# Attention phase: softmax-sum and reciprocal transfers merged, score and row-maximum matmuls split into 32-column tiles, and the chunk schedule rebalanced across engines

A Trainium2 kernel in raw Bass, reviewed for correctness before it was run.

## The reference

~~~python
import numpy as np
import jax
import jax.numpy as jnp
def _softmax(x, axis=-1):
    return jax.nn.softmax(x, axis=axis)
def _gelu(x):
    return jax.nn.gelu(x, approximate=True)
def _silu(x):
    return jax.nn.silu(x)
def _sigmoid(x):
    return jax.nn.sigmoid(x)
def _layernorm(x, axis=-1, eps=1e-05):
    m = jnp.mean(x, axis=axis, keepdims=True)
    v = jnp.var(x, axis=axis, keepdims=True)
    return (x - m) / jnp.sqrt(v + eps)
def _scatter_add(tgt, idx, src, axis=0):
    return tgt.at[idx].add(src)
def _segment_sum(src, seg, n):
    return jax.ops.segment_sum(src, seg, n)
kernel_name = 'mk_prb_d1_jaxref_r4_046dae'
def setup_inputs(seed: int=0):
    np.random.seed(seed)
    _w = jnp.asarray
    def _L0_attn_setup():
        import jax, jax.numpy as jnp
        import numpy as np
        D_MODEL = 1024
        N_HEADS = 32
        HEAD_DIM = D_MODEL // N_HEADS
        CLIP_QKV = 8.0
        ALIBI_BIAS_MAX = 8.0
        LN_EPS = 1e-05
        def _alibi_slopes(n_heads: int, bias_max: float) -> jnp.ndarray:
            next_pow2 = 2 ** int(np.ceil(np.log2(n_heads)))
            m = np.arange(1, next_pow2 + 1, dtype=np.float32) * (bias_max / next_pow2)
            slopes = 1.0 / np.power(2.0, m)
            if next_pow2 != n_heads:
                slopes = np.concatenate([slopes[1::2], slopes[::2]])[:n_heads]
            return jnp.asarray(slopes)
        def _layer_norm(x, w, b):
            mu = jnp.mean(x, axis=-1, keepdims=True)
            var = jnp.mean(jnp.square(x - mu), axis=-1, keepdims=True)
            return (x - mu) * jax.lax.rsqrt(var + LN_EPS) * w + b
        key = jax.random.key(seed)
        ks = jax.random.split(key, 3)
        B, S = (1, 512)
        hidden_states = jax.random.normal(ks[0], (B, S, D_MODEL), dtype=jnp.float32)
        Wqkv = jax.random.normal(ks[1], (3 * D_MODEL, D_MODEL), dtype=jnp.float32) * 0.02
        Wout = jax.random.normal(ks[2], (D_MODEL, D_MODEL), dtype=jnp.float32) * 0.02
        return {'hidden_states': hidden_states, 'Wqkv': Wqkv, 'q_ln_w': jnp.ones((D_MODEL,), jnp.float32), 'q_ln_b': jnp.zeros((D_MODEL,), jnp.float32), 'k_ln_w': jnp.ones((D_MODEL,), jnp.float32), 'k_ln_b': jnp.zeros((D_MODEL,), jnp.float32), 'Wout': Wout}
    _L0_attn_in = _L0_attn_setup()
    def _L0_ffn_setup():
        import jax, jax.numpy as jnp
        import numpy as np
        def binarize_weight(W):
            alpha = jnp.mean(jnp.abs(W), axis=tuple(range(1, W.ndim)), keepdims=True)
            return alpha * jnp.sign(W)
        key = jax.random.key(seed)
        k1, k2, k3 = jax.random.split(key, 3)
        B, S, D_IN, D_OUT = (4, 512, 1024, 1024)
        x = jax.random.normal(k1, (B, S, D_IN), dtype=jnp.float32)
        weight_real = jax.random.normal(k2, (D_OUT, D_IN), dtype=jnp.float32)
        bias = jax.random.normal(k3, (D_OUT,), dtype=jnp.float32)
        return {'x': x, 'weight_real': weight_real, 'bias': bias}
    _L0_ffn_in = _L0_ffn_setup()
    _d = {'L0_attn_hidden_states': _L0_attn_in['hidden_states'], 'L0_attn_Wqkv': _L0_attn_in['Wqkv'], 'L0_attn_q_ln_w': _L0_attn_in['q_ln_w'], 'L0_attn_q_ln_b': _L0_attn_in['q_ln_b'], 'L0_attn_k_ln_w': _L0_attn_in['k_ln_w'], 'L0_attn_k_ln_b': _L0_attn_in['k_ln_b'], 'L0_attn_Wout': _L0_attn_in['Wout'], 'L0_ffn_weight_real': _L0_ffn_in['weight_real'], 'L0_ffn_bias': _L0_ffn_in['bias']}
    _x0 = _d['L0_attn_hidden_states']
    _d['L0_attn_hidden_states'] = jax.random.normal(jax.random.fold_in(jax.random.key(seed), 1), (2, 1024, 1024), dtype=_x0.dtype)
    del _x0
    return _d
def reference(L0_attn_hidden_states, L0_attn_Wqkv, L0_attn_q_ln_w, L0_attn_q_ln_b, L0_attn_k_ln_w, L0_attn_k_ln_b, L0_attn_Wout, L0_ffn_weight_real, L0_ffn_bias):
    def _L0_attn_ref(hidden_states, Wqkv, q_ln_w, q_ln_b, k_ln_w, k_ln_b, Wout):
        import jax, jax.numpy as jnp
        import numpy as np
        D_MODEL = 1024
        N_HEADS = 32
        HEAD_DIM = D_MODEL // N_HEADS
        CLIP_QKV = 8.0
        ALIBI_BIAS_MAX = 8.0
        LN_EPS = 1e-05
        def _alibi_slopes(n_heads: int, bias_max: float) -> jnp.ndarray:
            next_pow2 = 2 ** int(np.ceil(np.log2(n_heads)))
            m = np.arange(1, next_pow2 + 1, dtype=np.float32) * (bias_max / next_pow2)
            slopes = 1.0 / np.power(2.0, m)
            if next_pow2 != n_heads:
                slopes = np.concatenate([slopes[1::2], slopes[::2]])[:n_heads]
            return jnp.asarray(slopes)
        def _layer_norm(x, w, b):
            mu = jnp.mean(x, axis=-1, keepdims=True)
            var = jnp.mean(jnp.square(x - mu), axis=-1, keepdims=True)
            return (x - mu) * jax.lax.rsqrt(var + LN_EPS) * w + b
        B, S, _ = hidden_states.shape
        qkv = jnp.einsum('bsd,ed->bse', hidden_states, Wqkv)
        qkv = jnp.clip(qkv, -CLIP_QKV, CLIP_QKV)
        q, k, v = jnp.split(qkv, [D_MODEL, 2 * D_MODEL], axis=-1)
        q = _layer_norm(q, q_ln_w, q_ln_b)
        k = _layer_norm(k, k_ln_w, k_ln_b)
        q = q.reshape(B, S, N_HEADS, HEAD_DIM)
        k = k.reshape(B, S, N_HEADS, HEAD_DIM)
        v = v.reshape(B, S, N_HEADS, HEAD_DIM)
        scale = HEAD_DIM ** (-0.5)
        scores = jnp.einsum('bqhd,bkhd->bhqk', q, k) * scale
        slopes = _alibi_slopes(N_HEADS, ALIBI_BIAS_MAX)
        pos = jnp.arange(S)
        rel = (pos[None, :] - pos[:, None]).astype(jnp.float32)
        scores = scores + slopes[None, :, None, None] * rel[None, None]
        causal = pos[None, :] <= pos[:, None]
        scores = jnp.where(causal[None, None], scores, jnp.float32(-1e+30))
        probs = jax.nn.softmax(scores, axis=-1)
        out = jnp.einsum('bhqk,bkhd->bqhd', probs, v).reshape(B, S, D_MODEL)
        return jnp.einsum('bsd,ed->bse', out, Wout)
    def _L0_ffn_ref(x, weight_real, bias):
        import jax, jax.numpy as jnp
        import numpy as np
        def binarize_weight(W):
            alpha = jnp.mean(jnp.abs(W), axis=tuple(range(1, W.ndim)), keepdims=True)
            return alpha * jnp.sign(W)
        W = binarize_weight(weight_real)
        return jnp.einsum('bsi,oi->bso', x, W) + bias
    x = L0_attn_hidden_states
    xn = _layernorm(x, axis=-1)
    x = x + _L0_attn_ref(xn, L0_attn_Wqkv, L0_attn_q_ln_w, L0_attn_q_ln_b, L0_attn_k_ln_w, L0_attn_k_ln_b, L0_attn_Wout) + _L0_ffn_ref(xn, L0_ffn_weight_real, L0_ffn_bias)
    return x
_drawn_inputs = setup_inputs
def setup_inputs(seed=0):
    import zlib
    import numpy as np
    out = dict(_drawn_inputs(seed))
    spreads = {'L0_attn_q_ln_w': (1.0, 0.6),
     'L0_attn_q_ln_b': (0.0, 0.8),
     'L0_attn_k_ln_w': (1.0, 0.6),
     'L0_attn_k_ln_b': (0.0, 0.8)}
    factors = {'L0_attn_Wqkv': 8.0, 'L0_attn_Wout': 8.0}
    for name, (base, spread) in spreads.items():
        noise = np.random.default_rng([zlib.crc32(name.encode()), seed]).standard_normal(out[name].shape)
        drawn = base * np.exp(spread * noise) if base else spread * noise
        out[name] = jnp.asarray(drawn.astype(out[name].dtype))
    for name, factor in factors.items():
        out[name] = (out[name] * factor).astype(out[name].dtype)
    return out
~~~

## The kernel before

This version passed the check below.

Parts that the change does not touch are left out, as marked.

~~~python
from contextlib import ExitStack
import concourse.bass as bass
from concourse import mybir
F32, F16, BF16, U16 = mybir.dt.float32, mybir.dt.float16, mybir.dt.bfloat16, mybir.dt.uint16
ALU = mybir.AluOpType
ACT = mybir.ActivationFunctionType
AX = mybir.AxisListType.X
P = 128
BATCH, SEQ, DM = 2, 1024, 1024
HEADS, DH = 32, 32
TOK = BATCH * SEQ
NT = TOK // P
KT = DM // P
QT = SEQ // P
HALF = 512
LN_EPS = 1e-5
CLIP = 8.0
SX = 256.0
SW = 256.0
GH = 4
NG = HEADS // GH
GROUPS = BATCH * NG
RING = 2
# ... lines 24 to 29 left out
def tile_loop(eng, step):
    step(0, 0, 0, first=True)
    with eng.Fori(0, NT // 2 - 1) as it:
        step(it * 2 + 1, 1, it)
        step(it * 2 + 2, 0, it + 1)
    step(NT - 1, 1, NT // 2 - 1)
def staggered_loop(eng, step):
    for t in range(2):
        step(t, t, 0, t)
    with eng.Fori(1, NT // 2 - 1) as it:
        for p in range(2):
            step(it * 2 + p, p, it, None)
    for t in range(NT - 2, NT):
        step(t, t % 2, t // 2, t)
def build_program(nc, x, wqkv_t, wout_t, wffn_t, ffn_bias, q_w, q_b, k_w, k_b,
                  ident_h, ident_b, mask_nat, mask_tr, q_fill, k_fill, k_extra, out):
    q_scr = nc.dram_tensor("q_scr", [HEADS, 2 * DH, TOK], F16, kind="Internal").ap()
    k_scr = nc.dram_tensor("k_scr", [HEADS, 2 * DH, TOK], F16, kind="Internal").ap()
    v_scr = nc.dram_tensor("v_scr", [NT, P, HEADS * DH], F32, kind="Internal").ap()
    s_scr = nc.dram_tensor("s_scr", [2 * GROUPS, GH, HALF], F32, kind="Internal").ap()
    r_scr = nc.dram_tensor("r_scr", [2 * GROUPS, GH, HALF], F32, kind="Internal").ap()
    base_scr = nc.dram_tensor("base_scr", [NT, P, DM], F32, kind="Internal").ap()
    ctx = ExitStack()
    with ctx:
        WORDS = 52864
        arena = ctx.enter_context(nc.sbuf_tensor("arena", [P, WORDS], F32))
        small = ctx.enter_context(nc.sbuf_tensor("small", [P, 288], F32))
        def f32(at, n):
            return arena[:, at:at + n]
        def f16(at, n):
            return arena[:, at:at + n // 2].bitcast(F16)
        at = 0
        idh = f16(at, P); at += P // 2
        idb = arena[:, at:at + P // 2].bitcast(BF16); at += P // 2
        mnat = arena[:, at:at + HALF // 2].bitcast(BF16); at += HALF // 2
        mtr = arena[:, at:at + P // 2].bitcast(BF16); at += P // 2
        ones = f32(at, P); at += P
        START = at
# ... lines 68 to 72 left out
        wf = [f32(START + KT * TOK + KT * DM + j * DM, DM) for j in range(KT)]
        stage = [f32(at + s * HALF, HALF) for s in range(2)]; at += 2 * HALF
        asum = [f32(at, DM)]; at += DM
        xc = [f32(at + s * DM, DM) for s in range(2)]; at += 2 * DM
# ... lines 77 to 96 left out
        STACKS = 3
# ... lines 98 to 100 left out
        PSLOTS = 4
        PW = GH * HALF
# ... lines 103 to 134 left out
        ps = ctx.enter_context(nc.psum_tensor("ps", [P, 8, HALF], F32))
        def banks(b, n):
            return ps[:, b:b + n, :].rearrange("p b n -> p (b n)")
        def bank16(b):
            return ps[:, b, :].bitcast(F16)
        def sem(name):
            return ctx.enter_context(nc.semaphore(name))
        const_ld = sem("const_ld")
        bc_ld = sem("bc_ld")
        bias_ld = sem("bias_ld")
        wf_ld = [sem(f"wf_ld{j}") for j in range(KT)]
        x_ld = [sem(f"x_ld{s}") for s in range(2)]
        w_ld = [sem(f"w_ld{s}") for s in range(2)]
        base_st = [sem(f"base_st{s}") for s in range(2)]
        t_st = [sem(f"t_st{s}") for s in range(2)]
        v_st = [sem(f"v_st{s}") for s in range(2)]
        v_ld = [sem(f"v_ld{s}") for s in range(2)]
        stack_ld = [sem(f"stack_ld{s}") for s in range(STACKS)]
        fill_ld = sem("fill_ld")
        rowa_ld = sem("rowa_ld")
        rowb_ld = sem("rowb_ld")
        s_st = sem("s_st")
        s_ld = sem("s_ld")
        r_st = sem("r_st")
        r_ld = sem("r_ld")
        base_ld = [sem(f"base_ld{s}") for s in range(2)]
        out_st = [sem(f"out_st{s}") for s in range(2)]
        setup = sem("setup")
        ones_set = sem("ones_set")
        alpha_set = sem("alpha_set")
        nb_part = sem("nb_part")
        w_hi = sem("w_hi")
        w_lo = sem("w_lo")
        sign_done = sem("sign_done")
        abs_done = sem("abs_done")
        asump_done = sem("asump_done")
        asumv_done = sem("asumv_done")
# ... lines 172 to 210 left out
        F, Q, K, V, WO = range(5)
        LNQ = {Q: "q", K: "k"}
        PIECES = []
        for j in range(GH):
            PIECES += [(j, [(0, 0, P, 0), (1, 0, 2 * P, P)]), (j, [(2, 0, 3 * P, 0)]), (j, [(3, 0, 4 * P, 0)])]
        NA = len(PIECES)
        for j in range(GH):
            PIECES += [(j, [(i, 0, HALF, 0)]) for i in range(4, QT)]
            PIECES += [(j, [(4, HALF, P, 0), (5, HALF, 2 * P, P)]), (j, [(6, HALF, 3 * P, 0)]),
                       (j, [(7, HALF, 4 * P, 0)])]
        ROWB, ROWA = 2, NA + 3
        ITEMS = len(PIECES) + 2
        RB = 3
        NATB, TRB, O_BANK, S_BANK = (4, 5, 6), (7, 0, 1), 2, 3
        CHUNKS = [(0, t) for t in range(QT // 2)] + [(1, t) for t in range(QT)]
        NC = len(CHUNKS)
        QB_END = (QT // 2 - 1, NC - 1)
        def span(c):
            qb, t = CHUNKS[c]
            at = max(0, P * t - HALF * qb)
            return qb, t, at, HALF - at
        NATS = [3, 4, 3, 2, 5, 5, 3, 4, 4, 4, 3, 2]
        assert sum(NATS) == ITEMS
        PV_AFTER = {(0, 3): [-2], (2, 1): [-1], (3, 0): [0], (4, 2): [1], (5, 2): [2], (6, 2): [3],
                    (7, 1): [4], (7, 3): [5], (8, 3): [6], (9, 3): [7, 8], (11, 0): [9]}
        def due(c, j):
            return sum(NATS[:c]) + NATS[c] * (j + 1) // GH
        ADDED = (1, 2, 4, 6)
        DIRECT = [qb == 0 or t not in ADDED for qb, t in CHUNKS]
        ADDS = len(ADDED) - 1
        def adds_for(k):
            n, c = k // NC, k % NC
            return 0 if DIRECT[c] else ADDS * n + max(1, ADDED.index(CHUNKS[c][1]))
        V_FIRST = NT - 4
        def use(s, pos):
            return ITEMS * s + pos - (1 if s or pos > ROWB else 0)
        def piece_at(pos):
            return PIECES[pos - (pos > ROWB) - (pos > ROWA)]
        def due_in_v(t, k):
            return (ITEMS * ((t - V_FIRST) * (KT - 1) + k + 1)) // ((NT - V_FIRST) * (KT - 1))
        def blk_no(n, qb):
            return 2 * n + qb
        def need(eng, s, v):
            if v > 0:
                eng.wait_ge(s, v)
        SCALE = float(DH) ** -0.5
        LOADS = 7
        def load_part(eng, n, part):
# ... lines 259 to 262 left out
            if part == 0:
                dst, src = ks[s][0:DH], hk[0:DH]
            elif part == 1:
                dst, src = ks[s][DH:3 * DH], hk
            elif part == 2:
                dst, src = ks[s][3 * DH:3 * DH + 3], k_extra[h0:h0 + GH].rearrange("j r t -> r j t")
            else:
                a, again = (part - 3) // 2, (part - 3) % 2
# ... lines 271 to 273 left out
                else:
                    dst, src = qs[s][0:2 * DH, a], hq[:, :, cols]
            eng.dma_start(dst, src).then_inc(stack_ld[s], 16)
        def stack_loaded(n):
            return 16 * LOADS * (n // STACKS + 1)
# ... lines 279 to 285 left out
        def _(sp):
# ... lines 287 to 300 left out
            for dst, src in ((idh, ident_h), (idb.bitcast(U16), ident_b), (mnat.bitcast(U16), mask_nat),
                             (mtr.bitcast(U16), mask_tr)):
                sp.dma_start(dst, src).then_inc(const_ld, 16)
            for j in range(KT):
                sp.dma_start(wf[j], wffn_t[j * P:(j + 1) * P, :]).then_inc(wf_ld[j], 16)
                if j == KT // 2 - 1:
                    load_x(2, 0, 1)
            for t in range(2):
                load_w(Q, t, t, 0)
            for dst, src in ((ln_w["q"], q_w), (ln_b["q"], q_b), (ln_w["k"], k_w), (ln_b["k"], k_b)):
                sp.dma_start(dst, src.partition_broadcast(P)).then_inc(bc_ld, 16)
            load_w(Q, 2, 0, 1)
            load_x(3, 1, 1)
# ... lines 314 to 324 left out
                with sp.Fori(0, NT // 2) as j:
                    for p in range(2):
                        load_w(blk, j * 2 + p, p, j)
            def store_v(t, p):
                sp.wait_ge(mm_out, ready(t + NT * V))
                sp.dma_start(v_scr[bass.ds(t, 1), :, :].rearrange("o p n -> p (o n)"),
                             vst[p]).then_inc(v_st[p], 16)
            def row_a_in(n):
                sp.wait_ge(nat_out, use(n, ROWA) + 1 + RB)
                sp.dma_start(qs[n % STACKS][P - 1:P, 0], row_a[n % 2][0:16, :]).then_inc(rowa_ld, 16)
            def row_b_in(n):
                sp.wait_ge(nat_out, (use(n + 1, ROWB) if n < GROUPS - 1 else use(GROUPS, 0)) + 1 + RB)
                sp.dma_start(qs[n % STACKS][P - 1:P, 1], row_b[n % 2][0:16, :]).then_inc(rowb_ld, 16)
            def sums_out(m):
                sp.wait_ge(s_out, m + 1)
                sp.dma_start(s_scr[m], os_sb[m % 2][0:P:DH, 1, :]).then_inc(s_st, 16)
                sp.wait_ge(s_st, 16 * (m + 1))
                need(sp, rec_done, m - 1)
                sp.dma_start(rin[m % 2], s_scr[m].rearrange("j (a q) -> (j a) q", q=16)).then_inc(s_ld, 16)
            def recips_in(m):
                sp.wait_ge(rec_done, m + 1)
                sp.dma_start(r_scr[m].rearrange("j (a q) -> (j a) q", q=16), rout[m % 2]).then_inc(r_st, 16)
                sp.wait_ge(r_st, 16 * (m + 1))
                need(sp, on_done, m - 1)
                for j in range(GH):
                    sp.dma_start(rb[m % 2][j * DH:(j + 1) * DH, :], r_scr[m, j].partition_broadcast(DH))\
                      .then_inc(r_ld, 16)
            def load_base(t, p):
                need(sp, c_out, t - 1)
                sp.dma_start(basec[p], base_scr[t]).then_inc(base_ld[p], 16)
                sp.dma_start(xres[p], x[t * P:(t + 1) * P, :]).then_inc(base_ld[p], 16)
            def store_out(t, p):
                sp.wait_ge(c_out, t + 1)
                sp.dma_start(out[t * P:(t + 1) * P, :], outc[p]).then_inc(out_st[p], 16)
            for t in range(2):
                load_w(WO, t, t, 0)
            for s in range(2):
                sp.wait_ge(t_st[s], stored(NT))
            for s in range(STACKS):
                sp.dma_start(qs[s][3 * DH:P].rearrange("p a j t -> p (a j t)"), q_fill).then_inc(fill_ld, 16)
                sp.dma_start(ks[s][3 * DH:P].rearrange("p j t -> p (j t)"), k_fill).then_inc(fill_ld, 16)
            sp.wait_ge(fill_ld, 16 * 2 * STACKS)
            for n in range(STACKS):
# ... lines 368 to 376 left out
            for n in range(2):
                for s in range(2):
                    sp.wait_ge(v_st[s], stored(QT // 2))
                load_vg(sp, n)
            for n in range(GROUPS):
                row_b_in(n)
                if n > 0:
# ... lines 384 to 388 left out
                recips_in(blk_no(n, 0))
            sp.wait_ge(st_done, NC * GH * (GROUPS - 2))
            for t in range(2):
                load_base(t, t)
            sp.wait_ge(st_done, NC * GH * (GROUPS - 1))
            sp.dma_start(bias, ffn_bias.partition_broadcast(P)).then_inc(bias_ld, 16)
            sums_out(blk_no(GROUPS - 1, 1))
            recips_in(blk_no(GROUPS - 1, 1))
# ... lines 397 to 404 left out
        def _(pool):
            for s in (rstd_done, lo_done):
                pool.sem_inc(s, RING)
            for col, value in ((expo, -0.5), (eps_x, LN_EPS), (eps_qk, LN_EPS * (SX * SW) ** 2),
                               (plus_sx, SX), (minus_sx, -SX)):
                nc.gpsimd.memset(col, value).then_inc(setup, 1)
            pool.wait_ge(setup, 5)
            def variance_plus(g, p, eps):
                pool.wait_ge(stats, ready(g))
                nc.gpsimd.tensor_tensor(var_eps[p], mv[p][:, 1:2], eps, ALU.add).then_inc(ve_done, 1)
                pool.wait_ge(ve_done, g + 1)
            def f_step(t, p):
                variance_plus(t, p, eps_x)
                nc.gpsimd.tensor_tensor(plain[p], var_eps[p], expo, ALU.pow).then_inc(pow_done, 1)
                pool.wait_ge(pow_done, t + 1)
                pool.wait_ge(xn_done, slot_free(t))
                nc.gpsimd.tensor_tensor(minus[p], plain[p], minus_sx, ALU.mult)
                nc.gpsimd.tensor_tensor(rs[p], plain[p], plus_sx, ALU.mult).then_inc(nb_part, 1)
                pool.wait_ge(nb_part, t + 1)
                nc.gpsimd.tensor_tensor(nb[p], mv[p][:, 0:1], minus[p], ALU.mult).then_inc(rstd_done, 1)
            for t in range(2):
                f_step(t, t)
            for j in range(1, KT // 2):
                pool.wait_ge(abs_done, j + 1)
                if j > 1:
                    pool.wait_ge(asump_done, j - 1)
                nc.gpsimd.tensor_tensor(asum[0], wf[0] if j == 1 else asum[0], wf[j], ALU.add)\
                  .then_inc(asump_done, 1)
            with pool.Fori(1, NT // 2) as i:
                for p in range(2):
                    f_step(i * 2 + p, p)
            for blk in (Q, K):
                def qk_step(t, p, j, first=False):
                    g, q = t + NT * blk, t + NT * (blk - 1)
                    variance_plus(g, p, eps_qk)
                    pool.wait_ge(u_done, slot_free(q))
                    nc.gpsimd.tensor_tensor(rs[p], var_eps[p], expo, ALU.pow).then_inc(rstd_done, 1)
                    pool.wait_ge(hi_done, ready(q))
                    nc.gpsimd.tensor_tensor(qhl[p][:, :, 1, :],
                                            u[p].rearrange("p (h d) -> p h d", h=HEADS),
                                            qhl[p][:, :, 0, :], ALU.subtract).then_inc(lo_done, 1)
                tile_loop(pool, qk_step)
            def o_norm(n, qb):
                m = blk_no(n, qb)
                pool.wait_ge(r_ld, 16 * GH * (m + 1))
                o = os_sb[m % 2][:, 0, :]
                nc.gpsimd.tensor_tensor(o, o, rb[m % 2], ALU.mult).then_inc(on_done, 1)
            def o_low(n, qb):
                m = blk_no(n, qb)
                pool.wait_ge(oh_done, m + 1)
                if (n, qb) == (0, 0):
                    for s in range(2):
                        pool.wait_ge(v_st[s], stored(NT // 2))
                part = [ot[n][:, s, qb * HALF:(qb + 1) * HALF] for s in range(2)]
                nc.gpsimd.tensor_tensor(part[1], os_sb[m % 2][:, 0, :], part[0], ALU.subtract).then_inc(ol_done, 1)
            def add_in(n, c):
                qb, t, at, w = span(c)
                k = n * NC + c
                pool.wait_ge(exp_done, GH * (k + 1))
                if t == ADDED[1]:
                    need(pool, pv_done, n * NC)
                need(pool, add_done, adds_for(k) - 1)
                former = p32[(k - 1) % PSLOTS] if t == ADDED[1] else acc[:, :, at:HALF]
                nc.gpsimd.tensor_tensor(acc[:, :, at:HALF], former, p32[k % PSLOTS][:, :, 0:w], ALU.add)\
                  .then_inc(add_done, 1)
            for n in range(GROUPS):
                for c in range(NC):
                    if not DIRECT[c] and CHUNKS[c][1] > ADDED[0]:
                        add_in(n, c)
                    if n > 0:
                        if c == 0:
                            o_norm(n - 1, 0)
                        if c == 3:
                            o_low(n - 1, 0)
                        if c == 5:
                            o_norm(n - 1, 1)
                        if c == 10:
                            o_low(n - 1, 1)
            for qb in range(2):
                o_norm(GROUPS - 1, qb)
                o_low(GROUPS - 1, qb)
            pool.wait_ge(bias_ld, 16)
            for t in range(NT):
                p = t % 2
                pool.wait_ge(base_ld[p], 32 * (t // 2 + 1))
                nc.gpsimd.tensor_tensor(basec[p], basec[p], xres[p], ALU.add).then_inc(xres_done, 1)
                pool.wait_ge(xres_done, t + 1)
                nc.gpsimd.tensor_tensor(basec[p], basec[p], bias, ALU.add).then_inc(resid_done, 1)
        @block.scalar
        def _(act):
            for s in (w_hi, xn_done, xh_done, xth_out, hi_done, qt_out):
                act.sem_inc(s, RING)
            for s in (*t_st, *v_st):
                act.sem_inc(s, 16)
            def split_hi(blk, t, p, j):
                act.wait_ge(w_ld[p], j * 16 + (16 * KT * (blk - 1) + 16))
                nc.scalar.activation(wsl[blk % 2][:, bass.ds(j, 1), 0, p * HALF:(p + 1) * HALF]
                                     .rearrange("p o n -> p (o n)"), stage[p], ACT.Copy, scale=SW)\
                  .then_inc(w_hi, 1)
# ... lines 504 to 533 left out
            def turn_out(scr, q, t, p, stores):
# ... lines 535 to 537 left out
                for c in range(2):
                    ins = nc.scalar.activation(
                        tbuf[p][:, c * half:(c + 1) * half, :],
                        bank16(4 + 2 * p + c).rearrange("p (j t) -> p j t", t=P), ACT.Copy)
                ins.then_inc(qt_out, 1)
                act.wait_ge(qt_out, ready(q))
                dst = scr.rearrange("h r t -> (h r) t").rearrange("(j p) t -> p j t", p=P)
                act.dma_start(dst[:, :, bass.ds(t * P, P)], tbuf[p]).then_inc(t_st[p], 16)
            for s in range(2):
                act.wait_ge(base_st[s], stored(NT // 2))
            for blk in (Q, K):
                act.wait_ge(mm_done, NT * blk)
                def qk_step(t, p, j, first=False):
                    q = t + NT * (blk - 1)
                    split_hi(blk + 1, t, p, j)
# ... lines 553 to 569 left out
            def exps(n, c, j):
# ... lines 571 to 576 left out
                act.wait_ge(st_done, x + 1)
                nc.scalar.activation(p32[k % PSLOTS][:, j, 0:w], ps[:, TRB[x % RB], 0:w],
                                     ACT.Exp, scale=SCALE).then_inc(exp_done, 1)
            def os_copy(n, qb):
                m = blk_no(n, qb)
                act.wait_ge(pv_done, n * NC + QB_END[qb] + 1)
                need(act, ol_done, m - 1)
                nc.scalar.activation(os_sb[m % 2][:, 0, :], ps[:, O_BANK, :], ACT.Copy).then_inc(o_out, 1)
                nc.scalar.activation(os_sb[m % 2][:, 1, :], ps[:, S_BANK, :], ACT.Copy).then_inc(s_out, 1)
            def o_high(n, qb):
                m = blk_no(n, qb)
                act.wait_ge(on_done, m + 1)
                if (n, qb) == (0, 0):
                    for s in range(2):
                        act.wait_ge(v_st[s], stored(NT // 2))
                nc.scalar.activation(ot[n][:, 0, qb * HALF:(qb + 1) * HALF], os_sb[m % 2][:, 0, :], ACT.Copy)\
                  .then_inc(oh_done, 1)
            act.wait_ge(mm_done, NT * 4)
            act.wait_ge(w_lo, ready(NT * 4 - 1))
            for n in range(GROUPS):
                for c in range(NC):
                    for j in range(GH):
                        exps(n, c, j)
                        if n > 0:
                            if (c, j) == (2, 0):
                                o_high(n - 1, 0)
                            if (c, j) == (2, 1):
                                os_copy(n - 1, 1)
                            if (c, j) == (9, 0):
                                o_high(n - 1, 1)
                            if (c, j) == (2, 3) and n < GROUPS - 1:
                                if n == 1:
                                    for s in range(2):
                                        act.wait_ge(v_st[s], stored(NT // 2))
                                load_vg(act, n + 1)
                            if j == 3 and 3 <= c < 3 + LOADS and n + 2 < GROUPS:
                                load_part(act, n + 2, c - 3)
                        if (c, j) == (6, 2):
                            os_copy(n, 0)
            o_high(GROUPS - 1, 0)
            os_copy(GROUPS - 1, 1)
            o_high(GROUPS - 1, 1)
        @block.vector
        def _(dve):
            for s in (w_lo, stats, xl_done, xtl_out, mm_out, u_done):
                dve.sem_inc(s, RING)
            dve.sem_inc(nat_out, RB)
            for s in base_st:
                dve.sem_inc(s, 16)
            nc.vector.memset(ones_w, SW).then_inc(ones_v, 1)
            nc.vector.memset(ones, 1.0).then_inc(ones_set, 1)
            def split_lo(blk, t, p, j):
                dve.wait_ge(w_hi, ready(t + NT * (blk - 1)))
                part = [wsl[blk % 2][:, bass.ds(j, 1), s, p * HALF:(p + 1) * HALF]
                        .rearrange("p o n -> p (o n)") for s in range(2)]
                nc.vector.scalar_tensor_tensor(part[1], stage[p], SW, part[0], ALU.mult, ALU.subtract)\
                  .then_inc(w_lo, 1)
            def statistics(g, p, between):
                for c in range(2):
                    ins = nc.vector.bn_stats(bst[p][:, 6 * c:6 * c + 6], xc[p][:, c * HALF:(c + 1) * HALF])
                ins.then_inc(bn_part, 1)
                dve.wait_ge(bn_part, g + 1)
                dve.wait_ge(rstd_done, slot_free(g))
# ... lines 640 to 650 left out
            def x_low(t, p):
                dve.wait_ge(xh_done, ready(t))
                nc.vector.tensor_tensor(xl[p], u[p], xh[p], ALU.subtract).then_inc(xl_done, 1)
            def f_step(t, p, j, last=False):
                xt_low(t - 1, 1 - p)
                if last:
# ... lines 657 to 693 left out
            for p in range(2):
                f_out(NT - 2 + p, p, NT // 2 - 1)
            def clipped(g, p, dst):
                dve.wait_ge(mm_done, g + 1)
                lim = CLIP * SX * SW
# ... lines 699 to 702 left out
            for blk in (Q, K):
                def qk_step(t, p, j, first=False):
                    g, q = t + NT * blk, t + NT * (blk - 1)
                    w, b = ln_w[LNQ[blk]], ln_b[LNQ[blk]]
# ... lines 707 to 717 left out
            def maxima(s, pos):
                j, parts = piece_at(pos)
                dve.wait_ge(nat_done, use(s, pos) + 1)
                for i, key, width, col in parts:
                    at = j * 4 + (i if i < 4 else 16 + i - 4 if key == 0 else 32 + i - 4)
# ... lines 723 to 727 left out
                    else:
                        ins = nc.vector.tensor_reduce(negm[s % 2][:, at:at + 1], tile, AX, ALU.max, negate=True)
                ins.then_inc(nat_out, 1)
            def both_halves(n):
                dve.wait_ge(nat_out, use(n, ITEMS - 1) + 1 + RB)
                nc.vector.tensor_tensor(negm[n % 2][:, 16:32], negm[n % 2][:, 16:32], negm[n % 2][:, 32:48],
                                        ALU.min).then_inc(negm_done, 1)
            def row_out(n, at, row, loads):
                dve.wait_ge(nat_done, at + 1)
                need(dve, loads, 16 * (n - 1))
                nc.vector.tensor_copy(row[n % 2][0:16, :], bank16(NATB[at % RB])[0:16, 0:P]).then_inc(nat_out, 1)
            def nat_item(s, pos):
                if pos == ROWB:
                    if s > 0:
                        row_out(s - 1, use(s, ROWB), row_b, rowb_ld)
                elif pos == ROWA:
                    row_out(s, use(s, ROWA), row_a, rowa_ld)
                else:
                    maxima(s, pos)
# ... lines 747 to 752 left out
                        nat_item(0, pos)
                dve.wait_ge(v_st[p], stored(j))
                clipped(t + NT * V, p, vst)
                split_lo(WO, t, p, j)
            def recips(n, qb):
                m = blk_no(n, qb)
                dve.wait_ge(s_ld, 16 * (m + 1))
                need(dve, r_st, 16 * (m - 1))
                nc.vector.reciprocal(rout[m % 2], rin[m % 2]).then_inc(rec_done, 1)
            for n in range(GROUPS):
                for pos in range(ITEMS):
                    if n < GROUPS - 1:
                        nat_item(n + 1, pos)
                    elif pos == 0:
                        row_out(n, use(GROUPS, 0), row_b, rowb_ld)
                    if pos == 15 and n > 0:
                        recips(n - 1, 1)
                    if pos == 31:
                        recips(n, 0)
            def c_out_step(t, p):
                dve.wait_ge(c_done, t + 1)
                dve.wait_ge(resid_done, t + 1)
                need(dve, out_st[p], 16 * (t // 2))
                nc.vector.scalar_tensor_tensor(outc[p], banks(4 + 2 * p, 2), 1.0 / (SX * SW), basec[p],
                                               ALU.mult, ALU.add).then_inc(c_out, 1)
            recips(GROUPS - 1, 1)
            c_out_step(0, 0)
            for t in range(1, NT):
                c_out_step(t, t % 2)
        @block.tensor
        def _(pe):
            for s in (xt_done, qt_done):
                pe.sem_inc(s, RING)
            pe.wait_ge(const_ld, 16 * 4)
            def turn_x(t, p):
# ... lines 788 to 790 left out
                for c, part in enumerate((xh[p], xl[p])):
                    for k in range(KT):
                        ins = nc.tensor.transpose(bank16(4 + 2 * p + c)[:, k * P:(k + 1) * P],
                                                  part[:, k * P:(k + 1) * P], idh)
                ins.then_inc(xt_done, 1)
            def product(dst, lhs, wparts, passes, between=None):
                order = [(a, b) for a in range(2) for b in range(2) if (a, b) in passes]
                for k in range(KT):
                    for a, b in order:
                        for c in range(2):
                            ins = nc.tensor.matmul(dst[c], lhs(k, a),
                                                   wparts[:, k, b, c * HALF:(c + 1) * HALF],
                                                   start=(k == 0 and (a, b) == order[0]),
# ... lines 804 to 807 left out
            THREE = ((0, 0), (0, 1), (1, 0))
            TWO = ((0, 0), (1, 0))
# ... lines 810 to 825 left out
            for c in range(2):
                for s in range(2):
                    ins = nc.tensor.matmul(ps[:, 2 + c, :], ones, asum[s][:, c * HALF:(c + 1) * HALF],
                                           start=(s == 0), stop=(s == 1))
            ins.then_inc(alpha_sum, 1)
            turn_x(2, 0)
            pe.wait_ge(alpha_set, 1)
# ... lines 833 to 840 left out
            def turn_qk(q, p):
                pe.wait_ge(lo_done, ready(q))
                pe.wait_ge(qt_out, slot_free(q))
                for m in range(HEADS // 2):
                    src = qhl[p][:, 2 * m:2 * m + 2, :, :].rearrange("p h s d -> p (h s d)")
                    ins = nc.tensor.transpose(bank16(4 + 2 * p + m // 8)[:, (m % 8) * P:(m % 8 + 1) * P],
                                              src, idh)
                ins.then_inc(qt_done, 1)
            for blk in (Q, K):
                pe.wait_ge(w_lo, ready(NT * blk - 1))
                def step(t, p, j, first=False):
                    block_product(blk, t, p)
                    if blk == K or not first:
                        turn_qk(t + (NT * (blk - 1) - 1), 1 - p)
                tile_loop(pe, step)
            def maxima(s, pos):
                j, parts = piece_at(pos)
                q, k = qs[s % STACKS], ks[s % STACKS]
                pe.wait_ge(nat_out, use(s, pos) + 1)
                for i, key, width, col in parts:
                    ins = nc.tensor.matmul(ps[:, NATB[use(s, pos) % RB], col:col + width],
                                           q[0:P - 1, i // 4, j, i % 4 * P:(i % 4 + 1) * P], k[0:P - 1, j, key:key + width],
                                           start=True, stop=True)
                ins.then_inc(nat_done, 1)
            def row(src, at):
                pe.wait_ge(nat_out, at + 1)
                nc.tensor.transpose(bank16(NATB[at % RB])[0:16, 0:P], src, idh).then_inc(nat_done, 1)
            def row_a_turn(n):
                pe.wait_ge(nat_out, use(n, NA) + 1 + RB)
                row(negm[n % 2][:, 0:16], use(n, ROWA))
            def row_b_turn(n, at):
                pe.wait_ge(negm_done, n + 1)
                row(negm[n % 2][:, 16:32], at)
            def nat_item(s, pos):
                if pos == ROWB:
                    if s > 0:
                        row_b_turn(s - 1, use(s, ROWB))
                elif pos == ROWA:
                    row_a_turn(s)
# ... lines 880 to 890 left out
                    block_product(V, t, t % 2)
                    continue
                if t == V_FIRST:
                    pe.wait_ge(fill_ld, 16 * 2 * STACKS)
                    pe.wait_ge(qt_out, ready(NT * 2 - 1))
                def between(k):
                    for pos in range(due_in_v(t, k - 1), due_in_v(t, k)):
                        nat_item(0, pos)
                block_product(V, t, t % 2, between)
            def scores(n, c, j):
                x = (n * NC + c) * GH + j
                qb, t, at, w = span(c)
                q, k = qs[n % STACKS], ks[n % STACKS]
                q0 = qb * HALF + at
                need(pe, exp_done, x - RB + 1)
                dst = ps[:, TRB[x % RB], 0:w]
                diagonal = q0 == P * t
                ins = nc.tensor.matmul(dst, k[:, j, t * P:(t + 1) * P], q[:, qb, j, at:at + w],
                                       start=True, stop=not diagonal)
                if diagonal:
                    ins = nc.tensor.matmul(dst[:, 0:P], idb, mtr, start=False, stop=True)
                ins.then_inc(st_done, 1)
            def with_v(k):
                n, c = k // NC, k % NC
                qb, t, at, w = span(c)
                first, last = t == 0, c == QB_END[qb]
                p, v = p32[k % PSLOTS], vg[n % 2]
                pe.wait_ge(exp_done, GH * (k + 1))
                if first:
                    need(pe, o_out, blk_no(n, qb))
                if c == 0:
                    pe.wait_ge(v_ld[n % 2], 16 * (n // 2 + 1))
                def dst(bank, j, at):
                    return ps[j * DH:(j + 1) * DH, bank, at:HALF]
                for j in range(GH):
                    ins = nc.tensor.matmul(dst(O_BANK, j, at), v[:, t, j, :], p[:, j, 0:w], start=first, stop=last)
                if first:
                    need(pe, s_out, blk_no(n, qb))
                if DIRECT[c]:
                    for j in range(GH):
                        ins = nc.tensor.matmul(dst(S_BANK, j, at), ones_w, p[:, j, 0:w],
                                               start=first, stop=last and qb == 0)
                if last and qb == 1:
                    pe.wait_ge(add_done, ADDS * (n + 1))
                    for j in range(GH):
                        ins = nc.tensor.matmul(dst(S_BANK, j, 0), ones_w, acc[:, j, :], start=False, stop=True)
                ins.then_inc(pv_done, 1)
            pe.wait_ge(mm_out, ready(NT * 4 - 1))
            pe.wait_ge(ones_v, 1)
            for n in range(GROUPS):
                pe.wait_ge(rowa_ld, 16 * (n + 1))
                for c in range(NC):
# ... lines 943 to 954 left out
            def out_product(t):
# ... lines 956 to 959 left out
                product([ps[:, 4 + 2 * (t % 2) + c, :] for c in range(2)],
                        lambda k, a: ot[b * NG + k][:, a, i * P:(i + 1) * P],
                        wo, THREE).then_inc(c_done, 1)
            pe.wait_ge(nat_out, use(GROUPS, 0) + 1 + RB)
            out_product(0)
            for k in range(GROUPS * NC - 2, GROUPS * NC):
                with_v(k)
            pe.wait_ge(exp_done, GROUPS * NC * GH)
            for t in range(1, NT):
                out_product(t)
_INS = ["L0_attn_hidden_states", "L0_attn_Wqkv", "L0_attn_Wout", "L0_ffn_weight_real", "L0_ffn_bias",
# ... lines 971 to 990 left out
def kernel(**inputs):
# ... lines 992 to 1007 left out
    args = [nc.dram_tensor(f"in_{n}", v.shape, mybir.dt.from_np(v.dtype), kind="ExternalInput").ap()
            for n, v in arrays.items()]
    out = nc.dram_tensor("out_dram", (TOK, DM), F32, kind="ExternalOutput").ap()
# ... lines 1011 to 1014 left out
~~~

## The change

The softmax sums now go from `os_sb` to `rin` in one SBUF-to-SBUF DMA instead of through `s_scr`. The four reciprocal broadcasts become one DMA with a stride-0 source. The score and row-maximum matmuls are cut into four 32-column pieces, one per PSUM quadrant, so that column tiles of the array can overlap. The tables `NATS`, `PV_AFTER` and `ADDED`, and the places of `o_norm`, `o_low`, `o_high` and `recips`, are moved so that no engine stalls on the shorter chain.

~~~diff
--- before.py
+++ after.py
@@ -45,9 +45,8 @@
                   ident_h, ident_b, mask_nat, mask_tr, q_fill, k_fill, k_extra, out):
     q_scr = nc.dram_tensor("q_scr", [HEADS, 2 * DH, TOK], F16, kind="Internal").ap()
     k_scr = nc.dram_tensor("k_scr", [HEADS, 2 * DH, TOK], F16, kind="Internal").ap()
     v_scr = nc.dram_tensor("v_scr", [NT, P, HEADS * DH], F32, kind="Internal").ap()
-    s_scr = nc.dram_tensor("s_scr", [2 * GROUPS, GH, HALF], F32, kind="Internal").ap()
     r_scr = nc.dram_tensor("r_scr", [2 * GROUPS, GH, HALF], F32, kind="Internal").ap()
     base_scr = nc.dram_tensor("base_scr", [NT, P, DM], F32, kind="Internal").ap()
     ctx = ExitStack()
     with ctx:
@@ -152,9 +151,8 @@
         stack_ld = [sem(f"stack_ld{s}") for s in range(STACKS)]
         fill_ld = sem("fill_ld")
         rowa_ld = sem("rowa_ld")
         rowb_ld = sem("rowb_ld")
-        s_st = sem("s_st")
         s_ld = sem("s_ld")
         r_st = sem("r_st")
         r_ld = sem("r_ld")
         base_ld = [sem(f"base_ld{s}") for s in range(2)]
@@ -228,15 +226,15 @@
         def span(c):
             qb, t = CHUNKS[c]
             at = max(0, P * t - HALF * qb)
             return qb, t, at, HALF - at
-        NATS = [3, 4, 3, 2, 5, 5, 3, 4, 4, 4, 3, 2]
+        NATS = [3, 4, 3, 4, 2, 5, 3, 4, 5, 3, 3, 3]
         assert sum(NATS) == ITEMS
-        PV_AFTER = {(0, 3): [-2], (2, 1): [-1], (3, 0): [0], (4, 2): [1], (5, 2): [2], (6, 2): [3],
-                    (7, 1): [4], (7, 3): [5], (8, 3): [6], (9, 3): [7, 8], (11, 0): [9]}
+        PV_AFTER = {(0, 2): [-2], (2, 1): [-1], (3, 0): [0], (4, 2): [1], (5, 2): [2], (6, 2): [3],
+                    (7, 1): [4], (8, 2): [5], (9, 1): [6], (10, 0): [7], (11, 0): [8], (11, 2): [9]}
         def due(c, j):
             return sum(NATS[:c]) + NATS[c] * (j + 1) // GH
-        ADDED = (1, 2, 4, 6)
+        ADDED = (1, 2, 3, 5)
         DIRECT = [qb == 0 or t not in ADDED for qb, t in CHUNKS]
         ADDS = len(ADDED) - 1
         def adds_for(k):
             n, c = k // NC, k % NC
@@ -336,20 +334,16 @@
                 sp.wait_ge(nat_out, (use(n + 1, ROWB) if n < GROUPS - 1 else use(GROUPS, 0)) + 1 + RB)
                 sp.dma_start(qs[n % STACKS][P - 1:P, 1], row_b[n % 2][0:16, :]).then_inc(rowb_ld, 16)
             def sums_out(m):
                 sp.wait_ge(s_out, m + 1)
-                sp.dma_start(s_scr[m], os_sb[m % 2][0:P:DH, 1, :]).then_inc(s_st, 16)
-                sp.wait_ge(s_st, 16 * (m + 1))
                 need(sp, rec_done, m - 1)
-                sp.dma_start(rin[m % 2], s_scr[m].rearrange("j (a q) -> (j a) q", q=16)).then_inc(s_ld, 16)
+                sp.dma_start(rin[m % 2], os_sb[m % 2][0:P:DH, 1, :]).then_inc(s_ld, 16)
             def recips_in(m):
                 sp.wait_ge(rec_done, m + 1)
                 sp.dma_start(r_scr[m].rearrange("j (a q) -> (j a) q", q=16), rout[m % 2]).then_inc(r_st, 16)
                 sp.wait_ge(r_st, 16 * (m + 1))
                 need(sp, on_done, m - 1)
-                for j in range(GH):
-                    sp.dma_start(rb[m % 2][j * DH:(j + 1) * DH, :], r_scr[m, j].partition_broadcast(DH))\
-                      .then_inc(r_ld, 16)
+                sp.dma_start(rb[m % 2], r_scr[m].unsqueeze(1).broadcast_to([GH, DH, HALF])).then_inc(r_ld, 16)
             def load_base(t, p):
                 need(sp, c_out, t - 1)
                 sp.dma_start(basec[p], base_scr[t]).then_inc(base_ld[p], 16)
                 sp.dma_start(xres[p], x[t * P:(t + 1) * P, :]).then_inc(base_ld[p], 16)
@@ -445,9 +439,9 @@
                                             qhl[p][:, :, 0, :], ALU.subtract).then_inc(lo_done, 1)
                 tile_loop(pool, qk_step)
             def o_norm(n, qb):
                 m = blk_no(n, qb)
-                pool.wait_ge(r_ld, 16 * GH * (m + 1))
+                pool.wait_ge(r_ld, 16 * (m + 1))
                 o = os_sb[m % 2][:, 0, :]
                 nc.gpsimd.tensor_tensor(o, o, rb[m % 2], ALU.mult).then_inc(on_done, 1)
             def o_low(n, qb):
                 m = blk_no(n, qb)
@@ -471,15 +465,15 @@
                 for c in range(NC):
                     if not DIRECT[c] and CHUNKS[c][1] > ADDED[0]:
                         add_in(n, c)
                     if n > 0:
-                        if c == 0:
+                        if c == 1:
                             o_norm(n - 1, 0)
-                        if c == 3:
+                        if c == 4:
                             o_low(n - 1, 0)
-                        if c == 5:
+                        if c == 7:
                             o_norm(n - 1, 1)
-                        if c == 10:
+                        if c == 11:
                             o_low(n - 1, 1)
             for qb in range(2):
                 o_norm(GROUPS - 1, qb)
                 o_low(GROUPS - 1, qb)
@@ -601,9 +595,9 @@
                             if (c, j) == (2, 0):
                                 o_high(n - 1, 0)
                             if (c, j) == (2, 1):
                                 os_copy(n - 1, 1)
-                            if (c, j) == (9, 0):
+                            if (c, j) == (10, 3):
                                 o_high(n - 1, 1)
                             if (c, j) == (2, 3) and n < GROUPS - 1:
                                 if n == 1:
                                     for s in range(2):
@@ -764,11 +758,11 @@
                     if n < GROUPS - 1:
                         nat_item(n + 1, pos)
                     elif pos == 0:
                         row_out(n, use(GROUPS, 0), row_b, rowb_ld)
-                    if pos == 15 and n > 0:
+                    if pos == 22 and n > 0:
                         recips(n - 1, 1)
-                    if pos == 31:
+                    if pos == 32:
                         recips(n, 0)
             def c_out_step(t, p):
                 dve.wait_ge(c_done, t + 1)
                 dve.wait_ge(resid_done, t + 1)
@@ -857,11 +851,13 @@
                 j, parts = piece_at(pos)
                 q, k = qs[s % STACKS], ks[s % STACKS]
                 pe.wait_ge(nat_out, use(s, pos) + 1)
                 for i, key, width, col in parts:
-                    ins = nc.tensor.matmul(ps[:, NATB[use(s, pos) % RB], col:col + width],
-                                           q[0:P - 1, i // 4, j, i % 4 * P:(i % 4 + 1) * P], k[0:P - 1, j, key:key + width],
-                                           start=True, stop=True)
+                    for r in range(0, P, DH):
+                        at = i % 4 * P + r
+                        ins = nc.tensor.matmul(ps[r:r + DH, NATB[use(s, pos) % RB], col:col + width],
+                                               q[0:P - 1, i // 4, j, at:at + DH], k[0:P - 1, j, key:key + width],
+                                               start=True, stop=True)
                 ins.then_inc(nat_done, 1)
             def row(src, at):
                 pe.wait_ge(nat_out, at + 1)
                 nc.tensor.transpose(bank16(NATB[at % RB])[0:16, 0:P], src, idh).then_inc(nat_done, 1)
@@ -902,14 +898,15 @@
                 qb, t, at, w = span(c)
                 q, k = qs[n % STACKS], ks[n % STACKS]
                 q0 = qb * HALF + at
                 need(pe, exp_done, x - RB + 1)
-                dst = ps[:, TRB[x % RB], 0:w]
                 diagonal = q0 == P * t
-                ins = nc.tensor.matmul(dst, k[:, j, t * P:(t + 1) * P], q[:, qb, j, at:at + w],
-                                       start=True, stop=not diagonal)
-                if diagonal:
-                    ins = nc.tensor.matmul(dst[:, 0:P], idb, mtr, start=False, stop=True)
+                for r in range(0, P, DH):
+                    dst = ps[r:r + DH, TRB[x % RB], 0:w]
+                    ins = nc.tensor.matmul(dst, k[:, j, t * P + r:t * P + r + DH], q[:, qb, j, at:at + w],
+                                           start=True, stop=not diagonal)
+                    if diagonal:
+                        ins = nc.tensor.matmul(dst[:, 0:P], idb[:, r:r + DH], mtr, start=False, stop=True)
                 ins.then_inc(st_done, 1)
             def with_v(k):
                 n, c = k // NC, k % NC
                 qb, t, at, w = span(c)
~~~

## The check

The check is the build for the chip, then a run in the instruction-level simulator with its race detector on. The run must end, and the outputs must be finite and agree with the reference within bounds. The ways it can end:

A. it passes
B. a data race: two accesses to the same memory (SBUF, PSUM or DRAM) that nothing orders, a PSUM bank conflict among them
C. a semaphore race: a wait that different increments can meet, or an increment or clear that is not ordered with a wait and can change what the wait sees
D. deadlock or hang: instructions wait on each other for ever, whether the build finds the cycle, the simulator stops, or the run times out
E. NaN or inf turns up in an output or on the way
F. wrong values: finite, but they differ from the reference by more than the check allows
G. a read of memory that was never written or still holds another tile's data, or an access out of bounds
H. the build refuses the kernel: no space, an operand or instruction that the hardware rules do not allow, or a check of the builder such as low-precision accumulation
I. the chip stops the program with an error

## The review, before the run

**Sums DMA.** `sp.dma_start(rin[m % 2], os_sb[m % 2][0:P:DH, 1, :])` pairs [4,512] with what was loaded as [128,16]. Both hold 2048 elements, and the (j a) q order is the one the DRAM detour gave. Unequal shapes have a precedent that passed: `row_a_in` copies [16,128] into `qs[...][P - 1:P, 0]`, which is [1,4,512].
- `s_ld` still gains 16 per m. `recips_in(m)` waits `rec_done` before the next `sums_out`, so no two of these loads overlap.
- With `s_st` gone, reuse of `os_sb[m % 2]` row 1 by `os_copy(m+2)` rests on `need(act, ol_done, m - 1)`. The chain is s_ld, rec_done, r_st, r_ld, on_done, oh_done, ol_done, and it is complete.
- Reuse of `rin` is held by `need(sp, rec_done, m - 1)`.

**Broadcast DMA.** The source is [4,32,512] with stride 0 in the middle and the destination is `rb` [128,512], 65536 elements each, in row order j·32+d. One DMA adds 16, and the only waiter became `16 * (m + 1)`. Reuse of `rb` is held by `need(sp, on_done, m - 1)`. No direct wait orders r_ld for (n,0) behind the pool's wait for (n-1,1), but the old code had the same gap and the buffers alternate. The builder must not mishandle a destination whose 128 partitions face a 4×32 source.

**Column tiles.** In `maxima`, `at = i % 4 * P + r` with 32 columns rebuilds the old 128-row output, and r = 0, 32, 64, 96 covers every partition the vector engine reads. In `scores`, `k[:, j, t*P+r ...]` and `idb[:, r:r + DH]` give rows r to r+31 of the scores and of `mtr`. Each mask matmul (start=False) directly follows its own quadrant's start=True. The Trainium skill's "PSUM — Partial Sum Buffer" puts the clear at bank × written quadrants, so the later quadrants' starts leave it alone. `with_v` already uses 32-column outputs at `j * DH` and increments once on the last matmul. K=127 with M=32 is new but keeps the old row extent.

**Schedule tables.** New `NATS` sums to 42, and `ITEMS` = 40 + 2. `PV_AFTER` holds -2 to 9 once each. The scores at (c,3) need exp (c,0), whose slot needs `with_v(c-4)`. Those are issued after (11,0) and (11,2) of the previous group, then (0,2), (2,1), (3,0), (4,2), (5,2), (6,2), (7,1), (8,2), (9,1), (10,0), each in time. Every one follows its own chunk's scores.

**Adds.** `ADDED = (1, 2, 3, 5)` means chunks 5, 6, 7, 9.
- The first add reads slot k-1, which is chunk 5 at full width 512.
- Chunk 9 starts at 128 with w = 384, matching `acc[:, :, at:HALF]`.
- Three adds per group match `ADDS * (n + 1)`.
- By `adds_for`, chunks 5 and 6 free after one add, 7 after two, 9 after three.
- S_BANK starts at t=0, takes t=4, 6, 7 directly and then `acc`, so every key is summed once.

**Deadlock.**
- Pool runs o_norm(n-1,0) at c=1, o_low at c=4, adds 6 and 7, o_norm(n-1,1) at c=7, add 9, o_low at c=11.
- o_low at c=4 needs act (2,0), which needs o_norm at c=1.
- `os_copy(n,0)` at (6,2) needs of Pool only that o_low, and it sits before the adds.
- `recips(n-1,1)` at pos 22 is reached in PE chunk 6. It needs `os_copy` at act (2,1), hence `with_v(-1)` after PE (2,1) and the previous group's adds.
- `recips(n,0)` at pos 32, in chunk 8, needs act (6,2).
- `o_high` at (10,3) needs o_norm at c=7, which needs exp 7.
- exp 11 needs add 7, which comes before that o_norm.
- SP's `row_a_in(n+1)` is needed only at the next group's start.

No cycle appears. The tail after the last group keeps its order.

**Numerics.** The contractions are unchanged; only the grouping of the fp32 sums moves.

Least trust: the two reshaped DMAs, in `sums_out` and `recips_in`, with `unsqueeze`/`broadcast_to` and the unequal shapes.

A 78%, B 5%, C 4%, D 4%, E 1%, F 3%, G 1%, H 4%, I 0%.

Forecast: A.

## The result

The version failed with a semaphore race.

~~~text
SemaphoreRace: SP (I-375) increments semaphore 131:r_ld from 32 to 48 and is not ordered after Pool (I-948)'s wait for it >= 32, which can be met by SP (I-365) (incremented it to 32) and also by this update: on hardware the wait may pass after either.
~~~

## The repair

A later version passed the same check. Against the failing version:

~~~diff
--- before.py
+++ after.py
@@ -148,19 +148,19 @@
         t_st = [sem(f"t_st{s}") for s in range(2)]
         v_st = [sem(f"v_st{s}") for s in range(2)]
         v_ld = [sem(f"v_ld{s}") for s in range(2)]
         stack_ld = [sem(f"stack_ld{s}") for s in range(STACKS)]
         fill_ld = sem("fill_ld")
         rowa_ld = sem("rowa_ld")
         rowb_ld = sem("rowb_ld")
         s_ld = sem("s_ld")
         r_st = sem("r_st")
-        r_ld = sem("r_ld")
+        r_ld = [sem(f"r_ld{s}") for s in range(2)]
         base_ld = [sem(f"base_ld{s}") for s in range(2)]
         out_st = [sem(f"out_st{s}") for s in range(2)]
         setup = sem("setup")
         ones_set = sem("ones_set")
         alpha_set = sem("alpha_set")
         nb_part = sem("nb_part")
         w_hi = sem("w_hi")
         w_lo = sem("w_lo")
         sign_done = sem("sign_done")
@@ -336,19 +336,20 @@
             def sums_out(m):
                 sp.wait_ge(s_out, m + 1)
                 need(sp, rec_done, m - 1)
                 sp.dma_start(rin[m % 2], os_sb[m % 2][0:P:DH, 1, :]).then_inc(s_ld, 16)
             def recips_in(m):
                 sp.wait_ge(rec_done, m + 1)
                 sp.dma_start(r_scr[m].rearrange("j (a q) -> (j a) q", q=16), rout[m % 2]).then_inc(r_st, 16)
                 sp.wait_ge(r_st, 16 * (m + 1))
                 need(sp, on_done, m - 1)
-                sp.dma_start(rb[m % 2], r_scr[m].unsqueeze(1).broadcast_to([GH, DH, HALF])).then_inc(r_ld, 16)
+                sp.dma_start(rb[m % 2], r_scr[m].unsqueeze(1).broadcast_to([GH, DH, HALF]))\
+                  .then_inc(r_ld[m % 2], 16)
             def load_base(t, p):
                 need(sp, c_out, t - 1)
                 sp.dma_start(basec[p], base_scr[t]).then_inc(base_ld[p], 16)
                 sp.dma_start(xres[p], x[t * P:(t + 1) * P, :]).then_inc(base_ld[p], 16)
             def store_out(t, p):
                 sp.wait_ge(c_out, t + 1)
                 sp.dma_start(out[t * P:(t + 1) * P, :], outc[p]).then_inc(out_st[p], 16)
             for t in range(2):
                 load_w(WO, t, t, 0)
@@ -434,19 +435,19 @@
                     pool.wait_ge(u_done, slot_free(q))
                     nc.gpsimd.tensor_tensor(rs[p], var_eps[p], expo, ALU.pow).then_inc(rstd_done, 1)
                     pool.wait_ge(hi_done, ready(q))
                     nc.gpsimd.tensor_tensor(qhl[p][:, :, 1, :],
                                             u[p].rearrange("p (h d) -> p h d", h=HEADS),
                                             qhl[p][:, :, 0, :], ALU.subtract).then_inc(lo_done, 1)
                 tile_loop(pool, qk_step)
             def o_norm(n, qb):
                 m = blk_no(n, qb)
-                pool.wait_ge(r_ld, 16 * (m + 1))
+                pool.wait_ge(r_ld[m % 2], 16 * (m // 2 + 1))
                 o = os_sb[m % 2][:, 0, :]
                 nc.gpsimd.tensor_tensor(o, o, rb[m % 2], ALU.mult).then_inc(on_done, 1)
             def o_low(n, qb):
                 m = blk_no(n, qb)
                 pool.wait_ge(oh_done, m + 1)
                 if (n, qb) == (0, 0):
                     for s in range(2):
                         pool.wait_ge(v_st[s], stored(NT // 2))
                 part = [ot[n][:, s, qb * HALF:(qb + 1) * HALF] for s in range(2)]
~~~

## Why

After the change each reciprocal load adds 16 to `r_ld` once. With m = `blk_no(n, qb)`, load 0 takes it to 16, load 1 to 32 and load 2 to 48. `o_norm` for block m waits `pool.wait_ge(r_ld, 16 * (m + 1))`. So the Pool wait for >= 32 in the message is block 1, `o_norm(0, 1)`. The update from 16 to 32 is load 1, and the update from 32 to 48 is load 2, `recips_in(blk_no(1, 0))`.

In `recips_in`, load 2 is issued after three waits. They are `sp.wait_ge(rec_done, m + 1)` for 3, `sp.wait_ge(r_st, 16 * (m + 1))` for 48, and `need(sp, on_done, m - 1)` for 1. The last proves only that `o_norm(0, 0)` is done. That is the right count for reuse of `rb[0]`, but it says nothing of Pool's wait on block 1. SP never waits on `r_ld`, and by the message load 2's increment is not ordered after load 1's either.

The other waits do not close the gap.
- `rec_done` of 3 comes from `recips(1, 0)`. That needs `os_copy(1, 0)`, placed at (6, 2) on the scalar engine.
- `os_copy(1, 0)` waits `need(act, ol_done, m - 1)`, here 1. That is `o_low(0, 0)`, at Pool's c = 4.
- `o_norm(0, 1)` stands later in Pool's code, at c = 7, behind the adds at c = 6 and c = 7.
- The scalar wait that does cover it, in `o_high(0, 1)`, stands at (10, 3), after `os_copy(1, 0)`.

So SP may issue load 2 while Pool still waits for 32. Increments of either load can then meet that wait, which is what the message says.

Odd blocks are safe. `o_high(n - 1, 0)` at (2, 0) waits for the `o_norm` of the even block before `os_copy(n - 1, 1)` at (2, 1). That fits the first report being load 2 against the wait for block 1.

The repair makes `r_ld` two semaphores. Load m increments `r_ld[m % 2]`, and Pool waits `16 * (m // 2 + 1)` on it. The next load on the same semaphore is m + 2, and its `need(sp, on_done, m - 1)` then demands `on_done` >= m + 1. Pool gives that increment only after its wait for load m has passed. Each semaphore therefore has at most one load outstanding, and the next update is ordered after the previous wait. This cures the race, because the existing `on_done` wait now guards the count as well as the buffer. All three hunks (declaration, increment, wait) are needed, and the repair contains nothing else. The column tiles, `NATS`, `PV_AFTER`, `ADDED` and the direct sums DMA stand unchanged in the passing version.

Why the earlier version passed is not settled. It had the same single `r_ld` and the same `need(sp, on_done, m - 1)`, with four increments per block. The printed lines give no chain there either from Pool's wait on block 1 to load 2. Part of what changed is distance. `o_norm(n - 1, 1)` moved from c = 5, ahead of every add of the group, to c = 7, behind two of them. `recips(n - 1, 1)` moved from pos 15 to pos 22, while `recips(n, 0)` moved only from 31 to 32. An order not traced here could explain the pass. It is not shown, and putting the old positions back was not run.

## On a chip

It could do harm only with two of these loads in flight together: the Trainium skill's "DMA: Bandwidth & Descriptors" says that when two DMAs in flight share one semaphore, a wait can pass before the earlier one has fully landed, because early completions of the later one fill the count. `o_norm` would then multiply by bytes of `rb[m % 2]` that load m had not yet written, giving wrong output without an error. By the code this needs load m, with m odd, still to be in flight when load m + 1 is issued, and SP's wait on `r_st` for store m + 1, issued behind load m on the same queue, speaks against that.

## The review in hindsight

The review found the place and argued it away: "No direct wait orders r_ld for (n,0) behind the pool's wait for (n-1,1), but the old code had the same gap and the buffers alternate." It then forecast A, with 4% on C.

Two assumptions in that sentence went unchecked. Alternating `rb` buffers, with the `on_done` wait, keep the next loads from overwriting bytes still to be read, but `r_ld` did not alternate: both buffers shared one count. And a pass of the old version showed only that its own schedule passed, while this change moved several of the instructions concerned.

Working it with numbers shows the fault. Load 2 needs `on_done` >= 1, the waiter for block 1 raises it to 2, and no other wait before load 2 reaches `o_norm(0, 1)`, now at Pool's c = 7. The review listed that position under deadlock and did not carry it back to the semaphore.

The same step was done properly for `s_ld`: it noted that `recips_in(m)` waits `rec_done` before the next `sums_out`. The least-trust pick, the shapes of the two DMAs, was accepted as written; both DMAs stand in the version that passed.

## What to carry to other kernels

When buffers alternate, check the load semaphore apart from the bytes: the next increment of that semaphore must be ordered after the wait on the previous one, or after the previous increments that this wait counts. A reuse wait that looks two loads back does not by itself guard one semaphore shared by both slots; with a semaphore per slot, check that it is met only after the previous wait on that slot's semaphore has passed. When a change only moves waits and increments in a schedule, work those orderings out again, because a pass of the earlier schedule does not prove them.
